# A change to a kernel

A Trainium2 kernel in raw Bass. Each change is traced through the code before it is run; then its result is given, and at the end why.

## The kernel

This version passes the check below.

~~~python
from contextlib import ExitStack
import concourse.bass as bass
from concourse import mybir
from concourse.alu_op_type import AluOpType as ALU
P = 128
F32 = mybir.dt.float32
BF16 = mybir.dt.bfloat16
I32 = mybir.dt.int32
U32 = mybir.dt.uint32
ACT = mybir.ActivationFunctionType
AX_X = mybir.AxisListType.X
LN_EPS = 1e-5
def adaln_moe_kernel(nc, x, ids, w1rw, w2b2, lang_vecs, shared_w, expert_w, out):
    S, B, H = x.shape
    A1, L, _ = w2b2.shape
    A = A1 - 1
    E = expert_w.shape[1]
    K2 = 2
    FF = K2 * P
    T = B * S
    assert S == P and H == P and shared_w.shape[1] == 2 * FF + K2 * H
    GROUPS = 2
    GB = B // GROUPS
    OVER = (T - P) // P
    TILES = E + OVER
    RARE = 4
    FIRST, KEPT, USED = 0, E, 2 * E
    AGAIN = 2 * E + 1
    ALL = AGAIN + E
    COUNT = ALL + 1
    ROW = H + 1
    NO_TOKEN = 4 * T
    slots_x = nc.dram_tensor("slots_x", (TILES * P, ROW), F32, kind="Internal").ap()
    out_rows = out.rearrange("b s h -> (b s) h")
    with ExitStack() as ctx:
        def sb(name, shape, dt=F32):
            return ctx.enter_context(nc.sbuf_tensor(name, shape, dt))
        def sem(name):
            return ctx.enter_context(nc.semaphore(name))
        bank = [ctx.enter_context(nc.psum_tensor(f"bank{i}", [P, 512], F32)) for i in range(8)]
        ident = sb("ident", [P, P])
        tri = sb("tri", [P, P], BF16)
        ones = sb("ones", [P, P], BF16)
        rev = sb("rev", [P, E])
        home = sb("home", [P, E])
        from_first = sb("from_first", [E, ALL], BF16)
        from_all = sb("from_all", [E, E + 1], BF16)
        behind = sb("behind", [1, E], BF16)
        thresholds = sb("thresholds", [E, OVER])
        bounds = sb("bounds", [1, OVER, E - 1])
        steps = sb("steps", [1, OVER])
        warm = sb("warm", [P, P], BF16)
        eps = sb("eps", [P, 1])
        lang_no = sb("lang_no", [P, 1])
        empty_row = sb("empty_row", [P, ROW])
        x_tok = sb("x_tok", [P, B, H])
        ids_sb = sb("ids_sb", [L, B], I32)
        w1_rw = sb("w1_rw", [P, L * A + E])
        w1_all = w1_rw[:, 0:L * A].rearrange("p (l a) -> p l a", l=L)
        rw = w1_rw[:, L * A:L * A + E]
        w2_all = sb("w2_all", [A + 1, L, H])
        vec_rows = sb("vec_rows", [L, A + 2 * H])
        sh_w = sb("sh_w", [P, 2 * FF + K2 * H])
        ex_w = sb("ex_w", [P, E, 2 * FF + K2 * H])
        lang_hot = sb("lang_hot", [L, B])
        params = sb("params", [P, 3 * B])
        w1_sel = sb("w1_sel", [P, B, A])
        xT = sb("xT", [P, B, S])
        hT = sb("hT", [A + 1, B, S])
        stats = sb("stats", [P, B, 6])
        mv = sb("mv", [P, B, 2])
        std = sb("std", [P, B])
        rstd = sb("rstd", [P, B])
        z_bias = sb("z_bias", [P, B])
        z = sb("z", [P, B, H])
        nT = sb("nT", [P, B, S])
        top = sb("top", [P, B])
        half_tanh = sb("half_tanh", [P, B])
        score = sb("score", [P, B])
        is_top = sb("is_top", [P, B, E])
        ranked = sb("ranked", [P, B, E])
        first = sb("first", [P, B])
        hot = sb("hot", [P, B, E], BF16)
        over_k = sb("over_k", [E, OVER])
        over_n = sb("over_n", [E, GROUPS], BF16)
        home_hot = sb("home_hot", [P, B, E])
        near = sb("near", [P, B, E])
        at_home = sb("at_home", [P, B, E])
        at_near = sb("at_near", [P, GB, E])
        beyond = sb("beyond", [P, GB, E])
        far = sb("far", [P, GB, E])
        at_last = sb("at_last", [P, B, E])
        place_hot = sb("place_hot", [P, B, E])
        table = sb("table", [P, AGAIN])
        slot = sb("slot", [P, B], U32)
        starts = sb("starts", [1, E])
        starts_kept = sb("starts_kept", [1, E])
        past = sb("past", [1, OVER, 2, E - 1])
        past_sum = sb("past_sum", [1, OVER])
        own = sb("own", [1, OVER])
        over_ex_f = sb("over_ex_f", [1, OVER])
        over_size = sb("over_size", [1, 1], I32)
        over_ex = sb("over_ex", [1, OVER], I32)
        x_rows = sb("x_rows", [P, B, ROW])
        sg = sb("sg", [P, 2, 512])
        hs = sb("hs", [P, K2, T])
        r_rows = sb("r_rows", [P, B, H])
        slot_x = sb("slot_x", [P, TILES, ROW])
        exT = sb("exT", [P, 2, P])
        eg = sb("eg", [P, 2, FF])
        eh = sb("eh", [P, 3, FF])
        ehT = sb("ehT", [P, 2, K2, P])
        y = sb("y", [P, TILES, H])
        x_in = [sem(f"x_in{i}") for i in range(GROUPS)]
        ids_in, vec_in, w1_in, w2_in = sem("ids_in"), sem("vec_in"), sem("w1_in"), sem("w2_in")
        sh_in, ex_in = sem("sh_in"), sem("ex_in")
        pool_const, dve_const, warm_set = sem("pool_const"), sem("dve_const"), sem("warm_set")
        lang_hot_done, params_ps, params_done = sem("lang_hot_done"), sem("params_ps"), sem("params_done")
        w1_even, w1_odd = sem("w1_even"), sem("w1_odd")
        xT_ps, xT_act, xT_dve = sem("xT_ps"), sem("xT_act"), sem("xT_dve")
        hT_ps, hT_act, hT_dve, v_ps = sem("hT_ps"), sem("hT_act"), sem("hT_dve"), sem("v_ps")
        stats_done, mv_done, std_done = sem("stats_done"), sem("mv_done"), sem("std_done")
        rstd_done, z_bias_done = sem("rstd_done"), sem("z_bias_done")
        z_act, z_dve, zT_ps, nT_act, nT_dve = sem("z_act"), sem("z_dve"), sem("zT_ps"), sem("nT_act"), sem("nT_dve")
        logits_ps, top_done, tanh_done, score_done = sem("logits_ps"), sem("top_done"), sem("tanh_done"), sem("score_done")
        is_top_done, ranked_done, first_done, hot_done = sem("is_top_done"), sem("ranked_done"), sem("first_done"), sem("hot_done")
        score_pool = sem("score_pool")
        count_ps, over_n_done, pos_ps, shift_ps = sem("count_ps"), sem("over_n_done"), sem("pos_ps"), sem("shift_ps")
        home_hot_done, place_hot_done, at_home_done = sem("home_hot_done"), sem("place_hot_done"), sem("at_home_done")
        table_done, near_done, at_near_done = sem("table_done"), sem("near_done"), sem("at_near_done")
        beyond_done, far_done, at_last_done, slot_done = sem("beyond_done"), sem("far_done"), sem("at_last_done"), sem("slot_done")
        starts_step, over_ex_done = sem("starts_step"), sem("over_ex_done")
        n_ps, scaled = sem("n_ps"), sem("scaled")
        fill_x, x_out, r_out = sem("fill_x"), sem("x_out"), sem("r_out")
        sg_ps, su_ps, sg_done, hs_done = sem("sg_ps"), sem("su_ps"), sem("sg_done"), sem("hs_done")
        sd_ps, r_done = sem("sd_ps"), sem("r_done")
        PIECES = [(E, E + 1), (E + 1, E + RARE), (0, 3), (3, E), (E + RARE, TILES)]
        slot_x_in = [sem(f"slot_x_in{i}") for i in range(len(PIECES))]
        class Run:
            def __init__(self, name, tiles):
                self.tiles = tiles
                self.n = len(tiles)
                self.over = sum(t >= E for t in tiles)
                self.exT_ps, self.exT_done = sem(f"{name}_exT_ps"), sem(f"{name}_exT_done")
                self.gu_ps, self.eg_done, self.eh_done = sem(f"{name}_gu_ps"), sem(f"{name}_eg_done"), sem(f"{name}_eh_done")
                self.ehT_ps, self.ehT_done = sem(f"{name}_ehT_ps"), sem(f"{name}_ehT_done")
                self.y_ps, self.y_done, self.y_out = sem(f"{name}_y_ps"), sem(f"{name}_y_done"), sem(f"{name}_y_out")
        rare = Run("rare", list(range(E + RARE, TILES)))
        main = Run("main", list(range(E, E + RARE)) + list(range(E)))
        def rare_in_use(engine):
            engine.wait_ge(over_ex_done, 2)
            return engine.value_load(over_size[0:1, 0:1], min_val=0, max_val=P * OVER) > P * RARE
        def piece_of(j):
            return next(i for i, (a, b) in enumerate(PIECES) if a <= j < b)
        WARM, VEC = 4, 5
        N_ROWS, NUM, TABLE = 6, 2, 3
        X_T = (0, 1, 0, 0)
        SH_BANKS = [(0, 1), (7, 5)]
        SH_Y = (4, 6, 2, 7)
        EX_X, EX_GU, EX_H, EX_Y = (2, 5), (0, 1), (4, 7), (3, 6)
        def pair(g, odd):
            return slice(g * GB + odd, (g + 1) * GB, 2)
        PAIRS = (0, 2, 1, 3, 4, 6, 5, 7)
        def pair_no(b):
            return 2 * (b // GB) + b % 2 + 1
        def h_place(b):
            at = (b % GB) // 2
            return bank[6 + b % 2][0:A, at * S:(at + 1) * S]
        def v_place(b):
            at = (b % GB) // 2
            return bank[(2, 3, 4, 5)[2 * (b // GB) + b % 2]][:, at * H:(at + 1) * H]
        def z_place(b):
            return bank[(0, 1, 6, 7, 7, 5, 4, 2)[b]][:, 0:S]
        numbers_ps = bank[NUM][:, 0:GB * E]
        def sh_y_place(b):
            return bank[SH_Y[b % len(SH_Y)]][:, 0:H]
        HT_ACT = (0, 2, 4, 6, 5, 7)
        HT_DVE = (1, 3)
        NT_DVE = (0, 4, 6)
        NT_ACT = (1, 2, 3, 5, 7)
        def relu_done(b):
            return (hT_dve, HT_DVE.index(b) + 1) if b in HT_DVE else (hT_act, HT_ACT.index(b) + 1)
        Z_ORDER = (0, 1, 2, 3, 4, 6, 5, 7)
        def zT_ready(b):
            return zT_ps, Z_ORDER.index(b) + 1
        def z_done(b):
            return (z_act if b % 2 else z_dve, b // 2 + 1)
        def nT_done(b):
            return (nT_dve, NT_DVE.index(b) + 1) if b in NT_DVE else (nT_act, NT_ACT.index(b) + 1)
        def load_numbers(engine, row, n, high):
            values = []
            for i in range(0, n, 4):
                regs = [engine.alloc_register(f"{row.name}_{k}") for k in range(i, min(i + 4, n))]
                engine.reg_load(regs, row[0:1, i:i + len(regs)])
                values += [engine.snap(r, min_val=0, max_val=high) for r in regs]
            return values
        block = ctx.enter_context(nc.Block())
        @block.sync
        def _(sp):
            sp.dma_start(x_tok[:, 0:GB, :], x[:, 0:GB, :]).then_inc(x_in[0], 16)
            sp.dma_start(vec_rows[:], lang_vecs).then_inc(vec_in, 16)
            sp.dma_start(w2_all[:], w2b2).then_inc(w2_in, 16)
            sp.dma_start(sh_w[:], shared_w).then_inc(sh_in, 16)
            sp.wait_ge(dve_const, 3)
            sp.dma_start(slots_x.rearrange("(j p) w -> p j w", p=P),
                         empty_row[:].unsqueeze(1).to_broadcast([P, TILES, ROW])).then_inc(fill_x, 16)
            sp.dma_start(ex_w[:, 0:E // 2, :], expert_w[:, 0:E // 2, :]).then_inc(ex_in, 16)
            sp.dma_start(ex_w[:, E // 2:E, :], expert_w[:, E // 2:E, :]).then_inc(ex_in, 16)
            sp.wait_ge(x_out, 16 * B)
            for i, (a, b) in enumerate(PIECES):
                sp.dma_start(slot_x[:, a:b, :], slots_x[a * P:b * P, :].rearrange("(j p) w -> p j w", p=P)
                             ).then_inc(slot_x_in[i], 16)
            for g in range(GROUPS):
                sp.wait_ge(r_done, (g + 1) * GB)
                sp.dma_start(out[g * GB:(g + 1) * GB].rearrange("b s h -> s b h"), r_rows[:, g * GB:(g + 1) * GB, :]
                             ).then_inc(r_out, 16)
            sp.wait_ge(slot_x_in[-1], 16)
            with sp.If(rare_in_use(sp)):
                sp.wait_ge(rare.y_out, 16 * rare.n)
            sp.wait_ge(main.y_out, 16 * main.n)
        @block.gpsimd
        def _(pool):
            nc.gpsimd.memset(ident[:], 0.0).then_inc(pool_const, 1)
            pool.wait_ge(pool_const, 1)
            nc.gpsimd.affine_select(out=ident[:], in_=ident[:], compare_op=ALU.not_equal, fill=1.0, base=0,
                                    pattern=[[-1, P]], channel_multiplier=1).then_inc(pool_const, 1)
            nc.gpsimd.iota(lang_no[:], [[0, 1]], base=0, channel_multiplier=1,
                           allow_small_or_imprecise_dtypes=True).then_inc(pool_const, 1)
            pool.wait_ge(ids_in, 16)
            lang = load_numbers(nc.gpsimd, ids_sb, B, L - 1)
            pool.wait_ge(w1_in, 16)
            for b in range(0, B, 2):
                nc.gpsimd.tensor_copy(w1_sel[:, b:b + 1, :], w1_all[:, bass.ds(lang[b], 1), :]).then_inc(w1_even, 1)
            nc.gpsimd.memset(tri[:], 1.0).then_inc(pool_const, 1)
            nc.gpsimd.memset(from_first[:, FIRST:E], float(P)).then_inc(pool_const, 1)
            nc.gpsimd.memset(from_first[:, KEPT:KEPT + E], 0.0).then_inc(pool_const, 1)
            nc.gpsimd.memset(from_first[:, USED:USED + 1], float(P)).then_inc(pool_const, 1)
            nc.gpsimd.memset(from_first[:, AGAIN:ALL], -float(P)).then_inc(pool_const, 1)
            nc.gpsimd.memset(from_all[:], float(P)).then_inc(pool_const, 1)
            pool.wait_ge(pool_const, 9)
            nc.gpsimd.affine_select(out=tri[:], in_=tri[:], compare_op=ALU.is_gt, fill=0.0, base=0,
                                    pattern=[[1, P]], channel_multiplier=-1).then_inc(pool_const, 1)
            nc.gpsimd.affine_select(out=from_first[:, FIRST:E], in_=from_first[:, FIRST:E], compare_op=ALU.is_gt,
                                    fill=0.0, base=0, pattern=[[1, E]], channel_multiplier=-1).then_inc(pool_const, 1)
            nc.gpsimd.affine_select(out=from_first[:, KEPT:KEPT + E], in_=from_first[:, KEPT:KEPT + E],
                                    compare_op=ALU.not_equal, fill=float(P), base=0, pattern=[[1, E]],
                                    channel_multiplier=-1).then_inc(pool_const, 1)
            nc.gpsimd.affine_select(out=from_first[:, AGAIN:ALL], in_=from_first[:, AGAIN:ALL], compare_op=ALU.is_gt,
                                    fill=float(P), base=0, pattern=[[1, E]], channel_multiplier=-1).then_inc(pool_const, 1)
            pool.wait_ge(pool_const, 13)
            nc.gpsimd.affine_select(out=from_first[:, AGAIN:ALL], in_=from_first[:, AGAIN:ALL],
                                    compare_op=ALU.not_equal, fill=0.0, base=0, pattern=[[1, E]],
                                    channel_multiplier=-1).then_inc(pool_const, 1)
            nc.gpsimd.affine_select(out=from_all[:], in_=from_all[:], compare_op=ALU.is_gt, fill=0.0, base=0,
                                    pattern=[[1, E + 1]], channel_multiplier=-1).then_inc(pool_const, 1)
            nc.gpsimd.iota(rev[:], [[-1, E]], base=E, channel_multiplier=0,
                           allow_small_or_imprecise_dtypes=True).then_inc(pool_const, 1)
            nc.gpsimd.iota(home[:], [[P, E]], base=0, channel_multiplier=0,
                           allow_small_or_imprecise_dtypes=True).then_inc(pool_const, 1)
            nc.gpsimd.iota(behind[:], [[-P, E]], base=P * (E - 1), channel_multiplier=0,
                           allow_small_or_imprecise_dtypes=True).then_inc(pool_const, 1)
            nc.gpsimd.iota(thresholds[:], [[P, OVER]], base=P, channel_multiplier=0,
                           allow_small_or_imprecise_dtypes=True).then_inc(pool_const, 1)
            nc.gpsimd.iota(bounds[:], [[P, OVER], [-P, E - 1]], base=P * (E - 2), channel_multiplier=0,
                           allow_small_or_imprecise_dtypes=True).then_inc(pool_const, 1)
            nc.gpsimd.iota(steps[:], [[P, OVER]], base=0, channel_multiplier=0,
                           allow_small_or_imprecise_dtypes=True).then_inc(pool_const, 1)
            nc.gpsimd.iota(x_rows[:, :, H].bitcast(I32), [[P, B]], base=0, channel_multiplier=1).then_inc(pool_const, 1)
            pool.wait_ge(tanh_done, 1)
            nc.gpsimd.tensor_scalar(score[:, 0:GB], half_tanh[:, 0:GB], 0.5, 0.5, ALU.mult, ALU.add
                                    ).then_inc(score_pool, 1)
            pool.wait_ge(pool_const, 22)
            pool.wait_ge(fill_x, 16)
            for b in range(B):
                pool.wait_ge(slot_done, b // GB + 1)
                pool.wait_ge(scaled, b + 1)
                nc.gpsimd.indirect_dma_start(
                    out=slots_x, out_offset=bass.IndirectOffsetOnAxis(ap=slot[:, b:b + 1], axis=0),
                    in_=x_rows[:, b, :], in_offset=None).then_inc(x_out, 16)
            def tiles_out(run):
                pool.wait_ge(r_out, 16 * GROUPS)
                for i, tile in enumerate(run.tiles):
                    pool.wait_ge(slot_x_in[piece_of(tile)], 16)
                    pool.wait_ge(run.y_done, i + 1)
                    nc.gpsimd.indirect_dma_start(
                        out=out_rows,
                        out_offset=bass.IndirectOffsetOnAxis(ap=slot_x[:, tile, H:H + 1].bitcast(U32), axis=0),
                        in_=y[:, tile, :], in_offset=None, bounds_check=T - 1, oob_is_err=False,
                        compute_op=ALU.add).then_inc(run.y_out, 16)
            with nc.gpsimd.If(rare_in_use(nc.gpsimd)):
                tiles_out(rare)
            tiles_out(main)
        @block.tensor
        def _(pe):
            def keep_warm(bk, n, blocks=4):
                for _ in range(n):
                    nc.tensor.matmul(bank[bk][:, 0:blocks * P], warm[:], warm[:].unsqueeze(1).to_broadcast([P, blocks, P]),
                                     start=True, stop=True)
            def turn_tokens(g):
                pe.wait_ge(x_in[g], 16)
                for b in range(g * GB, (g + 1) * GB):
                    half = 2 * g + (b % GB) // 2
                    at = b % 2 if g == 0 else b % GB
                    last = nc.tensor.transpose(bank[X_T[half]][:, at * S:(at + 1) * S], x_tok[:, b, :], ident[:])
                    if b % 2:
                        last.then_inc(xT_ps, 1)
            def start_v(g):
                for odd in range(2):
                    nc.tensor.matmul(bank[2 + 2 * g + odd][:, 0:2 * H], ident[:], x_tok[:, pair(g, odd), :],
                                     start=True, stop=False, skip_group_check=True)
            def adapter_down(g):
                for b in PAIRS[g * GB:(g + 1) * GB]:
                    if g:
                        pe.wait_ge(xT_act, 2)
                    else:
                        pe.wait_ge(xT_act if b < 2 else xT_dve, 1)
                    pe.wait_ge(w1_odd if b % 2 else w1_even, b // 2 + 1)
                    last = nc.tensor.matmul(h_place(b), w1_sel[:, b, :], xT[:, b, :], start=True, stop=True)
                    if b % GB >= 2:
                        last.then_inc(hT_ps, 1)
            def adapter_up(b):
                pe.wait_ge(*relu_done(b))
                last = nc.tensor.matmul(v_place(b), hT[:, b, :], w2_all[:, bass.ds(lang[b], 1), :], start=False,
                                        stop=(b % GB >= 2), skip_group_check=True)
                if b % GB >= 2:
                    last.then_inc(v_ps, 1)
            def turn_z(b):
                pe.wait_ge(*z_done(b))
                if b == 5:
                    pe.wait_ge(*z_done(7))
                if b == 7:
                    pe.wait_ge(place_hot_done, 1)
                nc.tensor.transpose(z_place(b), z[:, b, :], ident[:]).then_inc(zT_ps, 1)
            pe.wait_ge(warm_set, 1)
            keep_warm(WARM, 4)
            pe.wait_ge(ids_in, 16)
            lang = load_numbers(nc.tensor, ids_sb, B, L - 1)
            keep_warm(WARM, 3)
            pe.wait_ge(pool_const, 2)
            turn_tokens(0)
            start_v(0)
            pe.wait_ge(vec_in, 16)
            pe.wait_ge(lang_hot_done, 1)
            nc.tensor.matmul(bank[VEC][0:A, 0:B], vec_rows[:, 0:A], lang_hot[:], start=True, stop=True)
            nc.tensor.matmul(bank[VEC][:, B:2 * B], vec_rows[:, A:A + H], lang_hot[:], start=True, stop=True)
            nc.tensor.matmul(bank[VEC][:, 2 * B:3 * B], vec_rows[:, A + H:A + 2 * H], lang_hot[:], start=True, stop=True
                             ).then_inc(params_ps, 1)
            adapter_down(0)
            turn_tokens(1)
            pe.wait_ge(w2_in, 16)
            pe.wait_ge(dve_const, 1)
            for b in PAIRS[0:GB]:
                adapter_up(b)
            adapter_down(1)
            pe.wait_ge(params_done, 2)
            start_v(1)
            for b in PAIRS[GB:B]:
                adapter_up(b)
            keep_warm(1, 2)
            for b in range(GB):
                turn_z(b)
            def router(g):
                for b in range(g * GB, (g + 1) * GB):
                    pe.wait_ge(*nT_done(b))
                for b in range(g * GB, (g + 1) * GB):
                    last = nc.tensor.matmul(numbers_ps[:, (b % GB) * E:(b % GB + 1) * E], nT[:, b, :], rw,
                                            start=True, stop=True)
                last.then_inc(logits_ps, 1)
            def shared_up(i, u, first=0, end=GB):
                g, k = i // K2, i % K2
                if i >= 2:
                    pe.wait_ge(hs_done, i - 1)
                last = nc.tensor.matmul(bank[SH_BANKS[k][u]][:, first * S:end * S],
                                        sh_w[:, u * FF + k * P:u * FF + (k + 1) * P],
                                        nT[:, g * GB + first:g * GB + end, :], start=True, stop=True)
                if end == GB:
                    last.then_inc(su_ps if u else sg_ps, 1)
            def shared_down(b):
                pe.wait_ge(hs_done, K2 * (b // GB + 1))
                if b == 2:
                    pe.wait_ge(place_hot_done, 2)
                if b == 3:
                    pe.wait_ge(sg_done, 2 * K2)
                if b >= len(SH_Y):
                    pe.wait_ge(r_done, b - len(SH_Y) + 1)
                for k in range(K2):
                    last = nc.tensor.matmul(sh_y_place(b), hs[:, k, b * S:(b + 1) * S],
                                            sh_w[:, 2 * FF + k * H:2 * FF + (k + 1) * H],
                                            start=(k == 0), stop=(k == K2 - 1))
                last.then_inc(sd_ps, 1)
            def turn_n(g):
                if g:
                    pe.wait_ge(scaled, GB)
                for b in range(g * GB, (g + 1) * GB):
                    last = nc.tensor.transpose(bank[N_ROWS][:, (b % GB) * H:(b % GB + 1) * H], nT[:, b, :], ident[:])
                last.then_inc(n_ps, 1)
            def count(g):
                pe.wait_ge(hot_done, g + 1)
                for b in range(g * GB, (g + 1) * GB):
                    last = nc.tensor.matmul(bank[TABLE][0:E, COUNT:COUNT + 1], hot[:, b, :], ones[:, 0:1],
                                            start=False, stop=False, skip_group_check=True)
                last.then_inc(count_ps, 1)
            def places(g):
                at = numbers_ps
                nc.tensor.matmul(at, tri[:], hot[:, g * GB:(g + 1) * GB, :], start=True, stop=False,
                                 skip_group_check=True)
                for b in range((g + 1) * GB - 1):
                    after = max(b + 1, g * GB) - g * GB
                    last = nc.tensor.matmul(at[:, after * E:GB * E], ones[:],
                                            hot[:, b:b + 1, :].to_broadcast([P, GB - after, E]),
                                            start=False, stop=(b == (g + 1) * GB - 2), skip_group_check=True)
                last.then_inc(pos_ps, 1)
            keep_warm(TABLE, 2)
            router(0)
            turn_n(0)
            pe.wait_ge(sh_in, 16)
            shared_up(0, 0, 0, 2)
            pe.wait_ge(pool_const, 22)
            pe.wait_ge(dve_const, 4)
            nc.tensor.matmul(bank[TABLE][:, FIRST:FIRST + E], ones[0:1, :], behind[:], start=True, stop=False,
                             skip_group_check=True)
            count(0)
            places(0)
            pe.wait_ge(over_n_done, 1)
            nc.tensor.matmul(bank[TABLE][:, 0:ALL], over_n[:, 0:1].to_broadcast([E, P]), from_first[:], start=False, stop=False,
                             skip_group_check=True).then_inc(shift_ps, 1)
            shared_up(0, 0, 2, 4)
            shared_up(0, 1)
            for b in Z_ORDER[GB:B]:
                turn_z(b)
            router(1)
            turn_n(1)
            shared_up(1, 0)
            pe.wait_ge(table_done, 1)
            count(1)
            places(1)
            shared_up(1, 1, 0, 2)
            pe.wait_ge(over_n_done, 2)
            nc.tensor.matmul(bank[TABLE][:, AGAIN:ALL + 1], over_n[:, 1:2].to_broadcast([E, P]), from_all[:], start=False,
                             stop=True, skip_group_check=True).then_inc(shift_ps, 1)
            shared_up(1, 1, 2, 4)
            for i in range(K2, 2 * K2):
                shared_up(i, 0)
                shared_up(i, 1)
            pe.wait_ge(scaled, B)
            for b in range(B):
                shared_down(b)
            rare_used = rare_in_use(nc.tensor)
            expert = load_numbers(nc.tensor, over_ex, OVER, E - 1)
            def expert_tiles(run, expert):
                def turn_x(i):
                    pe.wait_ge(slot_x_in[piece_of(run.tiles[i])], 16)
                    if i >= 2:
                        pe.wait_ge(run.exT_done, i - 1)
                    nc.tensor.transpose(bank[EX_X[i % 2]][:, 0:P], slot_x[:, run.tiles[i], 0:H], ident[:]
                                        ).then_inc(run.exT_ps, 1)
                def gate_up(i):
                    pe.wait_ge(run.exT_done, i + 1)
                    if i >= 2:
                        pe.wait_ge(run.eh_done, i - 1)
                    if i < run.over:
                        last = nc.tensor.matmul(bank[EX_GU[i % 2]][:], exT[:, i % 2, :],
                                                ex_w[:, bass.ds(expert[i], 1), 0:2 * FF], start=True, stop=True)
                    else:
                        for k in range(2 * K2):
                            last = nc.tensor.matmul(bank[EX_GU[i % 2]][:, k * P:(k + 1) * P],
                                                    ex_w[:, expert[i], k * P:(k + 1) * P], exT[:, i % 2, :],
                                                    start=True, stop=True)
                    last.then_inc(run.gu_ps, 1)
                def turn_h(i):
                    pe.wait_ge(run.eh_done, i + 1)
                    if i >= 2:
                        pe.wait_ge(run.ehT_done, i - 1)
                    for k in range(K2):
                        last = nc.tensor.transpose(bank[EX_H[i % 2]][:, k * P:(k + 1) * P],
                                                   eh[:, i % 3, k * P:(k + 1) * P], ident[:])
                    last.then_inc(run.ehT_ps, 1)
                def down(i):
                    if i < run.over:
                        pe.wait_ge(run.ehT_done, i + 1)
                    else:
                        pe.wait_ge(run.eh_done, i + 1)
                    if i >= 2:
                        pe.wait_ge(run.y_done, i - 1)
                    for k in range(K2):
                        hidden = ehT[:, i % 2, k, :] if i < run.over else eh[:, i % 3, k * P:(k + 1) * P]
                        last = nc.tensor.matmul(bank[EX_Y[i % 2]][:, 0:H], hidden,
                                                ex_w[:, bass.ds(expert[i], 1), 2 * FF + k * H:2 * FF + (k + 1) * H],
                                                start=(k == 0), stop=(k == K2 - 1))
                    last.then_inc(run.y_ps, 1)
                turn_x(0)
                for i in range(run.n + 2):
                    if i + 1 < run.n:
                        turn_x(i + 1)
                    if i - 2 >= run.over:
                        down(i - 2)
                    if i < run.n:
                        gate_up(i)
                    if 0 <= i - 2 < run.over:
                        down(i - 2)
                    if 1 <= i <= run.over:
                        turn_h(i - 1)
            pe.wait_ge(r_done, B)
            pe.wait_ge(ex_in, 32)
            with nc.tensor.If(rare_used):
                expert_tiles(rare, expert[RARE:])
                pe.wait_ge(rare.y_done, rare.n)
            expert_tiles(main, expert[:RARE] + list(range(E)))
        @block.scalar
        def _(act):
            act.dma_start(ids_sb[:], ids.rearrange("(a b) -> a b", a=1).to_broadcast([L, B])).then_inc(ids_in, 16)
            act.dma_start(w1_rw[:], w1rw).then_inc(w1_in, 16)
            act.dma_start(x_tok[:, GB:B, :], x[:, GB:B, :]).then_inc(x_in[1], 16)
            act.wait_ge(warm_set, 2)
            nc.scalar.activation(std[:, 0:1], eps[:], ACT.Sqrt)
            def relu(b):
                act.wait_ge(hT_ps, pair_no(b))
                nc.scalar.activation(hT[0:A, b, :], h_place(b), ACT.Relu, bias=params[0:A, b:b + 1]
                                     ).then_inc(hT_act, 1)
            def deviation(g):
                act.wait_ge(mv_done, (g + 1) * GB)
                nc.scalar.activation(std[:, g * GB:(g + 1) * GB], mv[:, g * GB:(g + 1) * GB, 1], ACT.Sqrt, bias=eps[:]
                                     ).then_inc(std_done, 1)
            def normalize(b):
                act.wait_ge(z_bias_done, b // GB + 1)
                nc.scalar.activation(z[:, b, :], v_place(b), ACT.Identity, scale=rstd[:, b:b + 1],
                                     bias=z_bias[:, b:b + 1]).then_inc(z_act, 1)
            def affine(b):
                act.wait_ge(*zT_ready(b))
                nc.scalar.activation(nT[:, b, :], z_place(b), ACT.Identity, scale=params[:, B + b:B + b + 1],
                                     bias=params[:, 2 * B + b:2 * B + b + 1]).then_inc(nT_act, 1)
            def half_tanhs(g):
                act.wait_ge(top_done, g + 1)
                nc.scalar.activation(half_tanh[:, g * GB:(g + 1) * GB], top[:, g * GB:(g + 1) * GB], ACT.Tanh, scale=0.5
                                     ).then_inc(tanh_done, 1)
            def gate_silu(i):
                act.wait_ge(sg_ps, i + 1)
                if i >= 2:
                    act.wait_ge(hs_done, i - 1)
                nc.scalar.activation(sg[:, i % 2, :], bank[SH_BANKS[i % K2][0]][:], ACT.Silu).then_inc(sg_done, 1)
            def scale_rows(b):
                act.wait_ge(n_ps, b // GB + 1)
                act.wait_ge(score_done if b // GB else score_pool, 1)
                nc.scalar.activation(x_rows[:, b, 0:H], bank[N_ROWS][:, (b % GB) * H:(b % GB + 1) * H],
                                     ACT.Copy, scale=score[:, b:b + 1]).then_inc(scaled, 1)
            act.wait_ge(xT_ps, 1)
            nc.scalar.activation(xT[:, 0:2, :], bank[X_T[0]][:, 0:2 * S], ACT.Copy).then_inc(xT_act, 1)
            act.wait_ge(params_done, 1)
            relu(0)
            relu(2)
            act.wait_ge(xT_ps, 4)
            nc.scalar.activation(xT[:, GB:B, :], bank[X_T[2]][:], ACT.Copy).then_inc(xT_act, 1)
            for b in PAIRS[GB:B]:
                relu(b)
            deviation(0)
            normalize(1)
            normalize(3)
            act.wait_ge(params_done, 2)
            affine(1)
            affine(2)
            affine(3)
            deviation(1)
            act.wait_ge(std_done, GROUPS)
            nc.scalar.activation(half_tanh[:, B - 1:B], eps[:], ACT.Silu)
            half_tanhs(0)
            normalize(5)
            normalize(7)
            scale_rows(0)
            affine(5)
            affine(7)
            for b in range(1, GB):
                scale_rows(b)
            gate_silu(0)
            half_tanhs(1)
            for b in range(GB, B):
                scale_rows(b)
            for i in range(1, 2 * K2):
                gate_silu(i)
            def expert_tiles(run):
                def x_evacuate(i):
                    act.wait_ge(run.exT_ps, i + 1)
                    if i >= 2:
                        act.wait_ge(run.gu_ps, i - 1)
                    nc.scalar.activation(exT[:, i % 2, :], bank[EX_X[i % 2]][:, 0:P], ACT.Copy).then_inc(run.exT_done, 1)
                def h_evacuate(i):
                    act.wait_ge(run.ehT_ps, i + 1)
                    if i >= 2:
                        act.wait_ge(run.y_ps, i - 1)
                    nc.scalar.activation(ehT[:, i % 2, :, :], bank[EX_H[i % 2]][:, 0:FF], ACT.Copy).then_inc(run.ehT_done, 1)
                x_evacuate(0)
                for i in range(run.n + 1):
                    if i + 1 < run.n:
                        x_evacuate(i + 1)
                    if i < run.n:
                        act.wait_ge(run.gu_ps, i + 1)
                        if i >= 2:
                            act.wait_ge(run.eh_done, i - 1)
                        nc.scalar.activation(eg[:, i % 2, :], bank[EX_GU[i % 2]][:, 0:FF], ACT.Silu
                                             ).then_inc(run.eg_done, 1)
                    if 1 <= i <= run.over:
                        h_evacuate(i - 1)
            with nc.scalar.If(rare_in_use(nc.scalar)):
                expert_tiles(rare)
                act.wait_ge(rare.eh_done, rare.n)
            expert_tiles(main)
        @block.vector
        def _(dve):
            nc.vector.memset(warm[:], 0.0).then_inc(warm_set, 1)
            nc.vector.memset(eps[:], LN_EPS).then_inc(warm_set, 1)
            nc.vector.memset(hT[A:A + 1, :, :], 1.0).then_inc(dve_const, 1)
            nc.vector.memset(empty_row[:], 0.0).then_inc(dve_const, 1)
            dve.wait_ge(dve_const, 2)
            nc.vector.memset(empty_row[:, H:ROW].bitcast(I32), NO_TOKEN).then_inc(dve_const, 1)
            nc.vector.memset(ones[:], 1.0).then_inc(dve_const, 1)
            dve.wait_ge(ids_in, 16)
            dve.wait_ge(pool_const, 3)
            nc.vector.tensor_scalar(lang_hot[:], ids_sb[:], lang_no[0:L, :], None, ALU.is_equal).then_inc(lang_hot_done, 1)
            lang = load_numbers(nc.vector, ids_sb, B, L - 1)
            dve.wait_ge(w1_in, 16)
            def select_w1(b):
                nc.vector.tensor_copy(w1_sel[:, b:b + 1, :], w1_all[:, bass.ds(lang[b], 1), :]).then_inc(w1_odd, 1)
            def relu(b):
                dve.wait_ge(hT_ps, pair_no(b))
                nc.vector.tensor_scalar(hT[0:A, b, :], h_place(b), params[0:A, b:b + 1], 0.0,
                                        ALU.add, ALU.max).then_inc(hT_dve, 1)
            def statistics(b):
                dve.wait_ge(v_ps, pair_no(b))
                nc.vector.bn_stats(stats[:, b, :], v_place(b)).then_inc(stats_done, 1)
            def mean_var(b):
                dve.wait_ge(stats_done, PAIRS.index(b) + 1)
                nc.vector.bn_aggr(mv[:, b, :], stats[:, b, :]).then_inc(mv_done, 1)
            def deviation(g):
                dve.wait_ge(std_done, g + 1)
                nc.vector.reciprocal(rstd[:, g * GB:(g + 1) * GB], std[:, g * GB:(g + 1) * GB]).then_inc(rstd_done, 1)
            def bias_of_z(g):
                dve.wait_ge(rstd_done, g + 1)
                nc.vector.scalar_tensor_tensor(out=z_bias[:, g * GB:(g + 1) * GB], in0=mv[:, g * GB:(g + 1) * GB, 0],
                                               scalar=-1.0, in1=rstd[:, g * GB:(g + 1) * GB],
                                               op0=ALU.mult, op1=ALU.mult).then_inc(z_bias_done, 1)
            def normalize(b):
                dve.wait_ge(rstd_done, b // GB + 1)
                nc.vector.tensor_scalar(z[:, b, :], v_place(b), mv[:, b, 0:1], rstd[:, b:b + 1],
                                        ALU.subtract, ALU.mult).then_inc(z_dve, 1)
            def affine(b):
                dve.wait_ge(*zT_ready(b))
                dve.wait_ge(params_done, 2)
                nc.vector.tensor_scalar(nT[:, b, :], z_place(b), params[:, B + b:B + b + 1],
                                        params[:, 2 * B + b:2 * B + b + 1], ALU.mult, ALU.add).then_inc(nT_dve, 1)
            select_w1(1)
            select_w1(3)
            dve.wait_ge(xT_ps, 2)
            nc.vector.tensor_copy(xT[:, 2:GB, :], bank[X_T[1]][:, 0:2 * S]).then_inc(xT_dve, 1)
            dve.wait_ge(params_ps, 1)
            nc.vector.tensor_copy(params[0:A, 0:B], bank[VEC][0:A, 0:B]).then_inc(params_done, 1)
            select_w1(5)
            select_w1(7)
            dve.wait_ge(params_done, 1)
            relu(1)
            relu(3)
            nc.vector.tensor_copy(params[:, B:3 * B], bank[VEC][:, B:3 * B]).then_inc(params_done, 1)
            for b in PAIRS[0:GB]:
                statistics(b)
            for b in PAIRS[0:GB]:
                mean_var(b)
            deviation(0)
            normalize(0)
            bias_of_z(0)
            normalize(2)
            affine(0)
            for b in PAIRS[GB:B]:
                statistics(b)
            for b in PAIRS[GB:B]:
                mean_var(b)
            def shared_hidden(i):
                g, k = i // K2, i % K2
                dve.wait_ge(sg_done, i + 1)
                dve.wait_ge(su_ps, i + 1)
                nc.vector.tensor_tensor(hs[:, k, g * GB * S:(g + 1) * GB * S], sg[:, i % 2, :], bank[SH_BANKS[k][1]][:],
                                        ALU.mult).then_inc(hs_done, 1)
            def residual(b):
                dve.wait_ge(sd_ps, b + 1)
                nc.vector.tensor_tensor(r_rows[:, b, :], sh_y_place(b), x_tok[:, b, :], ALU.add).then_inc(r_done, 1)
            def of(g, t):
                return t[:, g * GB:(g + 1) * GB]
            def numbers(g):
                return numbers_ps.rearrange("p (b e) -> p b e", b=GB)
            def every_batch(row):
                return row.unsqueeze(1).to_broadcast([P, GB, E])
            def find_top(g):
                dve.wait_ge(logits_ps, g + 1)
                nc.vector.tensor_reduce(of(g, top), numbers(g), AX_X, ALU.max).then_inc(top_done, 1)
            def find_is_top(g):
                dve.wait_ge(top_done, g + 1)
                nc.vector.tensor_tensor(of(g, is_top), numbers(g), of(g, top).unsqueeze(2).to_broadcast([P, GB, E]),
                                        ALU.is_equal).then_inc(is_top_done, 1)
            def find_ranked(g):
                dve.wait_ge(is_top_done, g + 1)
                nc.vector.tensor_tensor(of(g, ranked), of(g, is_top), every_batch(rev[:]), ALU.mult).then_inc(ranked_done, 1)
            def find_first(g):
                dve.wait_ge(ranked_done, g + 1)
                nc.vector.tensor_reduce(of(g, first), of(g, ranked), AX_X, ALU.max).then_inc(first_done, 1)
            def find_hot(g):
                dve.wait_ge(first_done, g + 1)
                nc.vector.tensor_tensor(of(g, hot), of(g, ranked), of(g, first).unsqueeze(2).to_broadcast([P, GB, E]),
                                        ALU.is_equal).then_inc(hot_done, 1)
            def find_over_n(g):
                dve.wait_ge(count_ps, g + 1)
                if g:
                    dve.wait_ge(over_n_done, g)
                nc.vector.tensor_scalar(over_k[:], thresholds[:], bank[TABLE][0:E, COUNT:COUNT + 1], None, ALU.is_lt,
                                        ALU.add, accum_out=over_n[:, g:g + 1]).then_inc(over_n_done, 1)
            def find_home_hot(g):
                dve.wait_ge(hot_done, g + 1)
                nc.vector.tensor_tensor(of(g, home_hot), of(g, hot), every_batch(home[:]), ALU.mult).then_inc(home_hot_done, 1)
            def find_place_hot(g):
                dve.wait_ge(pos_ps, g + 1)
                nc.vector.tensor_tensor(of(g, place_hot), numbers(g), of(g, hot), ALU.mult).then_inc(place_hot_done, 1)
            def find_at_home(g):
                dve.wait_ge(home_hot_done, g + 1)
                dve.wait_ge(place_hot_done, g + 1)
                nc.vector.tensor_tensor(of(g, at_home), of(g, place_hot), of(g, home_hot), ALU.add).then_inc(at_home_done, 1)
            def find_slot(g):
                dve.wait_ge(at_last_done, g + 1)
                with nc.allow_low_precision(reason="whole numbers below 2**11"):
                    nc.vector.tensor_reduce(of(g, slot), of(g, at_last), AX_X, ALU.add).then_inc(slot_done, 1)
            dve.wait_ge(pool_const, 22)
            find_top(0)
            find_is_top(0)
            find_ranked(0)
            find_first(0)
            find_hot(0)
            deviation(1)
            find_home_hot(0)
            find_over_n(0)
            find_place_hot(0)
            bias_of_z(1)
            find_at_home(0)
            dve.wait_ge(shift_ps, 1)
            nc.vector.scalar_tensor_tensor(out=of(0, near), in0=of(0, place_hot), scalar=float(P),
                                           in1=every_batch(bank[TABLE][:, FIRST:FIRST + E]),
                                           op0=ALU.is_ge, op1=ALU.mult).then_inc(near_done, 1)
            dve.wait_ge(near_done, 1)
            dve.wait_ge(at_home_done, 1)
            nc.vector.tensor_tensor(of(0, at_last), of(0, near), of(0, at_home), ALU.add).then_inc(at_last_done, 1)
            find_slot(0)
            nc.vector.tensor_copy(table[:], bank[TABLE][:, 0:AGAIN]).then_inc(table_done, 1)
            normalize(4)
            normalize(6)
            affine(4)
            affine(6)
            shared_hidden(0)
            find_top(1)
            find_is_top(1)
            find_ranked(1)
            find_first(1)
            find_hot(1)
            find_home_hot(1)
            find_over_n(1)
            find_place_hot(1)
            dve.wait_ge(tanh_done, 2)
            nc.vector.tensor_scalar(of(1, score), of(1, half_tanh), 0.5, 0.5, ALU.mult, ALU.add).then_inc(score_done, 1)
            dve.wait_ge(place_hot_done, 2)
            dve.wait_ge(table_done, 1)
            nc.vector.tensor_tensor(beyond[:], of(1, place_hot), every_batch(table[:, KEPT:KEPT + E]), ALU.subtract
                                    ).then_inc(beyond_done, 1)
            nc.vector.scalar_tensor_tensor(out=of(1, near), in0=of(1, place_hot), scalar=float(P),
                                           in1=every_batch(table[:, FIRST:FIRST + E]),
                                           op0=ALU.is_ge, op1=ALU.mult).then_inc(near_done, 1)
            find_at_home(1)
            dve.wait_ge(beyond_done, 1)
            dve.wait_ge(shift_ps, 2)
            nc.vector.scalar_tensor_tensor(out=far[:], in0=beyond[:], scalar=float(P),
                                           in1=every_batch(bank[TABLE][:, AGAIN:AGAIN + E]),
                                           op0=ALU.is_ge, op1=ALU.mult).then_inc(far_done, 1)
            dve.wait_ge(near_done, 2)
            dve.wait_ge(at_home_done, 2)
            nc.vector.tensor_tensor(at_near[:], of(1, near), of(1, at_home), ALU.add).then_inc(at_near_done, 1)
            dve.wait_ge(far_done, 1)
            dve.wait_ge(at_near_done, 1)
            nc.vector.tensor_tensor(of(1, at_last), far[:], at_near[:], ALU.add).then_inc(at_last_done, 1)
            find_slot(1)
            shared_hidden(1)
            nc.vector.tensor_tensor(starts_kept[:], table[0:1, FIRST:E], table[0:1, KEPT:KEPT + E], ALU.add
                                    ).then_inc(starts_step, 1)
            nc.vector.tensor_tensor(past[:, :, 0, :], table[0:1, 1:E].unsqueeze(1).to_broadcast([1, OVER, E - 1]),
                                    bounds[:], ALU.is_le).then_inc(starts_step, 1)
            nc.vector.tensor_scalar(own[:], steps[:], table[0:1, USED:USED + 1], float(E - 1), ALU.is_ge, ALU.mult
                                    ).then_inc(starts_step, 1)
            dve.wait_ge(starts_step, 3)
            nc.vector.tensor_tensor(starts[:], starts_kept[:], bank[TABLE][0:1, AGAIN:ALL], ALU.add).then_inc(starts_step, 1)
            dve.wait_ge(starts_step, 4)
            nc.vector.tensor_tensor(past[:, :, 1, :], starts[:, 1:E].unsqueeze(1).to_broadcast([1, OVER, E - 1]),
                                    bounds[:], ALU.is_le).then_inc(starts_step, 1)
            dve.wait_ge(starts_step, 5)
            nc.vector.tensor_reduce(past_sum[:], past[:].rearrange("p j k e -> p j (k e)"), AX_X, ALU.add
                                    ).then_inc(starts_step, 1)
            dve.wait_ge(starts_step, 6)
            nc.vector.tensor_tensor(over_ex_f[:], past_sum[:], own[:], ALU.subtract).then_inc(starts_step, 1)
            nc.vector.tensor_copy(over_size[:], bank[TABLE][0:1, ALL:ALL + 1]).then_inc(over_ex_done, 1)
            dve.wait_ge(starts_step, 7)
            nc.vector.tensor_copy(over_ex[:], over_ex_f[:]).then_inc(over_ex_done, 1)
            shared_hidden(2)
            shared_hidden(3)
            for b in range(B):
                residual(b)
            def expert_tiles(run):
                def gated(i):
                    dve.wait_ge(run.eg_done, i + 1)
                    if i >= 3:
                        dve.wait_ge(run.ehT_ps if i - 3 < run.over else run.y_ps, i - 2)
                    nc.vector.tensor_tensor(eh[:, i % 3, :], eg[:, i % 2, :], bank[EX_GU[i % 2]][:, FF:2 * FF],
                                            ALU.mult).then_inc(run.eh_done, 1)
                def y_copy(i):
                    dve.wait_ge(run.y_ps, i + 1)
                    nc.vector.tensor_copy(y[:, run.tiles[i], :], bank[EX_Y[i % 2]][:, 0:H]).then_inc(run.y_done, 1)
                for i in range(run.n + 2):
                    if i >= 2:
                        y_copy(i - 2)
                    if i < run.n:
                        gated(i)
            with nc.vector.If(rare_in_use(nc.vector)):
                expert_tiles(rare)
            expert_tiles(main)
def kernel(**inputs):
    import numpy as _np
    import concourse.bacc as _bacc
    from concourse import mybir as _mybir
    from concourse.bass_utils import run_bass_kernel_spmd as _run
    a = {name: _np.asarray(value) for name, value in inputs.items()}
    L, H, A = a["L0_cond_W1"].shape
    E, _, FF = a["L0_ffn_expert_gate"].shape
    down = a["L0_ffn_expert_down"].reshape(E, FF // H, H, H).transpose(2, 0, 1, 3).reshape(H, E, FF // H * H)
    packed = {
        "x": a["x"].transpose(1, 0, 2),
        "ids": a["itok_B_0_8"],
        "w1rw": _np.concatenate([a["L0_cond_W1"].transpose(1, 0, 2).reshape(H, L * A), a["L0_ffn_router_w"].T], axis=1),
        "w2b2": _np.concatenate([a["L0_cond_W2"].transpose(1, 0, 2), a["L0_cond_b2"][None]], axis=0),
        "lang_vecs": _np.concatenate([a["L0_cond_b1"], a["L0_cond_gamma"], a["L0_cond_beta"]], axis=1),
        "shared_w": _np.concatenate([a["L0_ffn_shared_gate"], a["L0_ffn_shared_up"],
                                     a["L0_ffn_shared_down"].reshape(FF // H, H, H).transpose(1, 0, 2).reshape(H, FF)],
                                    axis=1),
        "expert_w": _np.concatenate([a["L0_ffn_expert_gate"].transpose(1, 0, 2),
                                     a["L0_ffn_expert_up"].transpose(1, 0, 2), down], axis=2),
    }
    nc = _bacc.Bacc("TRN2", target_bir_lowering=False, num_devices=1)
    arrays, args = {}, []
    for name, value in packed.items():
        value = _np.ascontiguousarray(value)
        arrays[f"in_{name}_dram"] = value
        args.append(nc.dram_tensor(f"in_{name}_dram", value.shape, _mybir.dt.from_np(value.dtype), kind="ExternalInput").ap())
    out = nc.dram_tensor("out_dram", a["x"].shape, _mybir.dt.float32, kind="ExternalOutput").ap()
    adaln_moe_kernel(nc, *args, out)
    r = _run(nc, [arrays], core_ids=[0])
    return r.results[0]["out_dram"]
~~~

## The check

Each version is built for the chip and then run in the instruction-level simulator with its race detector on. The run must end, and the outputs must be finite and agree with the reference within bounds. A version can fail by a data race, a semaphore race, a deadlock, NaN or inf, wrong values, a read of memory that it has not written, or a refusal by the build. The simulator fills memory that was never written with NaN and refuses most reads of bytes that still belong to an earlier tile. The race detector takes semaphore waits and drains, with what follows from them, as order. Queue order serves between TensorE's matmuls and transposes, except in the row-tile case below; on another engine it does not order a compute instruction's write after an earlier compute instruction's read, whatever the distance. It also counts as data races, when nothing orders them, two engines on one PSUM bank and 32-partition quadrant, reads included; two matmuls from different row tiles of one tiling mode into one bank and quadrant; and two Pool instructions in which different Q7 cores both read or both write the same 16 partitions, the cores being counted from each operand's start partition. A wait on an engine's compute instruction covers its earlier compute instructions. Most reads of SBUF or PSUM bytes last written under another tensor's name are refused, padding included.

## Change 1, to the kernel above

~~~diff
--- before.py
+++ after.py
@@ -134,7 +134,7 @@
         fill_x, x_out, r_out = sem("fill_x"), sem("x_out"), sem("r_out")
         sg_ps, su_ps, sg_done, hs_done = sem("sg_ps"), sem("su_ps"), sem("sg_done"), sem("hs_done")
         sd_ps, r_done = sem("sd_ps"), sem("r_done")
-        PIECES = [(E, E + 1), (E + 1, E + RARE), (0, 3), (3, E), (E + RARE, TILES)]
+        PIECES = [*((E + i, E + i + 1) for i in range(RARE)), *((i, i + 2) for i in range(0, E, 2)), (E + RARE, TILES)]
         slot_x_in = [sem(f"slot_x_in{i}") for i in range(len(PIECES))]
         class Run:
             def __init__(self, name, tiles):
@@ -170,7 +170,7 @@
             at = (b % GB) // 2
             return bank[(2, 3, 4, 5)[2 * (b // GB) + b % 2]][:, at * H:(at + 1) * H]
         def z_place(b):
-            return bank[(0, 1, 6, 7, 7, 5, 4, 2)[b]][:, 0:S]
+            return bank[(0, 1, 6, 7, 2, 5, 4, 7)[b]][:, 0:S]
         numbers_ps = bank[NUM][:, 0:GB * E]
         def sh_y_place(b):
             return bank[SH_Y[b % len(SH_Y)]][:, 0:H]
@@ -198,12 +198,14 @@
         @block.sync
         def _(sp):
             sp.dma_start(x_tok[:, 0:GB, :], x[:, 0:GB, :]).then_inc(x_in[0], 16)
-            sp.dma_start(vec_rows[:], lang_vecs).then_inc(vec_in, 16)
+            sp.dma_start(x_tok[:, GB:B, :], x[:, GB:B, :]).then_inc(x_in[1], 16)
             sp.dma_start(w2_all[:], w2b2).then_inc(w2_in, 16)
+            sp.wait_ge(x_in[1], 16)
             sp.dma_start(sh_w[:], shared_w).then_inc(sh_in, 16)
             sp.wait_ge(dve_const, 3)
             sp.dma_start(slots_x.rearrange("(j p) w -> p j w", p=P),
                          empty_row[:].unsqueeze(1).to_broadcast([P, TILES, ROW])).then_inc(fill_x, 16)
+            sp.wait_ge(sh_in, 16)
             sp.dma_start(ex_w[:, 0:E // 2, :], expert_w[:, 0:E // 2, :]).then_inc(ex_in, 16)
             sp.dma_start(ex_w[:, E // 2:E, :], expert_w[:, E // 2:E, :]).then_inc(ex_in, 16)
             sp.wait_ge(x_out, 16 * B)
@@ -328,17 +330,16 @@
                 pe.wait_ge(*z_done(b))
                 if b == 5:
                     pe.wait_ge(*z_done(7))
-                if b == 7:
+                if b == 4:
                     pe.wait_ge(place_hot_done, 1)
                 nc.tensor.transpose(z_place(b), z[:, b, :], ident[:]).then_inc(zT_ps, 1)
             pe.wait_ge(warm_set, 1)
-            keep_warm(WARM, 4)
-            pe.wait_ge(ids_in, 16)
-            lang = load_numbers(nc.tensor, ids_sb, B, L - 1)
-            keep_warm(WARM, 3)
+            keep_warm(WARM, 7)
             pe.wait_ge(pool_const, 2)
             turn_tokens(0)
             start_v(0)
+            pe.wait_ge(ids_in, 16)
+            lang = load_numbers(nc.tensor, ids_sb, B, L - 1)
             pe.wait_ge(vec_in, 16)
             pe.wait_ge(lang_hot_done, 1)
             nc.tensor.matmul(bank[VEC][0:A, 0:B], vec_rows[:, 0:A], lang_hot[:], start=True, stop=True)
@@ -362,7 +363,6 @@
             def router(g):
                 for b in range(g * GB, (g + 1) * GB):
                     pe.wait_ge(*nT_done(b))
-                for b in range(g * GB, (g + 1) * GB):
                     last = nc.tensor.matmul(numbers_ps[:, (b % GB) * E:(b % GB + 1) * E], nT[:, b, :], rw,
                                             start=True, stop=True)
                 last.then_inc(logits_ps, 1)
@@ -510,7 +510,7 @@
         def _(act):
             act.dma_start(ids_sb[:], ids.rearrange("(a b) -> a b", a=1).to_broadcast([L, B])).then_inc(ids_in, 16)
             act.dma_start(w1_rw[:], w1rw).then_inc(w1_in, 16)
-            act.dma_start(x_tok[:, GB:B, :], x[:, GB:B, :]).then_inc(x_in[1], 16)
+            act.dma_start(vec_rows[:], lang_vecs).then_inc(vec_in, 16)
             act.wait_ge(warm_set, 2)
             nc.scalar.activation(std[:, 0:1], eps[:], ACT.Sqrt)
             def relu(b):
@@ -563,13 +563,12 @@
             act.wait_ge(std_done, GROUPS)
             nc.scalar.activation(half_tanh[:, B - 1:B], eps[:], ACT.Silu)
             half_tanhs(0)
+            for b in range(GB):
+                scale_rows(b)
             normalize(5)
             normalize(7)
-            scale_rows(0)
             affine(5)
             affine(7)
-            for b in range(1, GB):
-                scale_rows(b)
             gate_silu(0)
             half_tanhs(1)
             for b in range(GB, B):
@@ -748,7 +747,6 @@
             normalize(6)
             affine(4)
             affine(6)
-            shared_hidden(0)
             find_top(1)
             find_is_top(1)
             find_ranked(1)
@@ -779,6 +777,7 @@
             dve.wait_ge(at_near_done, 1)
             nc.vector.tensor_tensor(of(1, at_last), far[:], at_near[:], ALU.add).then_inc(at_last_done, 1)
             find_slot(1)
+            shared_hidden(0)
             shared_hidden(1)
             nc.vector.tensor_tensor(starts_kept[:], table[0:1, FIRST:E], table[0:1, KEPT:KEPT + E], ALU.add
                                     ).then_inc(starts_step, 1)
~~~

### Trace

1. Hunks in order.
 - `PIECES` goes from 5 ranges to RARE single-tile ranges, then pairs over `range(0, E, 2)`, then the rare range. This touches `slot_x_in`, the reload DMAs and `piece_of`.
 - `z_place`: batch 4 moves from bank 7 to bank 2, and batch 7 from bank 2 to bank 7.
 - SP: the second half of `x_tok` replaces `vec_rows`. New waits are `x_in[1]` before `sh_w` and `sh_in` before `ex_w`.
 - `turn_z`: the `place_hot_done` wait moves from b 7 to b 4.
 - PE start: seven warm matmuls together; `ids_in` and the `lang` load come after `start_v(0)`.
 - `router`: the second loop header is removed, so waits and matmuls alternate.
 - ACT: `vec_rows` DMA replaces the x DMA, and `scale_rows(0..3)` all precede `normalize(5)`.
 - DVE: `shared_hidden(0)` moves from before `find_top(1)` to after `find_slot(1)`.

2. Pieces. B=8 (PAIRS), S=P=128, so T=1024 and OVER=7. E is set by inputs that are not printed; 8 is taken, giving TILES=15. The pieces are (8,9),(9,10),(10,11),(11,12),(0,2),(2,4),(4,6),(6,8),(12,15), nine in all, covering 0..14 once. `slot_x_in` is built by `len(PIECES)`, and each semaphore gets a single increment of 16. First main tile 8 gives piece 0, tile 3 gives piece 5, last tile 7 gives piece 7, rare tile 12 gives piece 8. PE and Pool both wait by `piece_of(tile)`, and `slot_x_in[-1]` is still the rare piece. An odd E would make the last pair overlap tile E; the deciding value is left out, and nothing printed points to an odd E. Four more semaphores on roughly a hundred stay under the 256 on the core, of which some are reserved.

3. Bank 2, batch 4. Could the transpose for b=4 overwrite group 0's numbers? Readers of bank 2 in group 0 are `find_top(0)`, `find_is_top(0)` and `find_place_hot(0)`, all on DVE. `if b == 4: pe.wait_ge(place_hot_done, 1)` waits on the last of them, and that covers the earlier two. Z_ORDER puts 4 first in group 1. `find_at_home(0)` reads SBUF only. The earlier contents, `v_place(0)` and `v_place(2)`, were released by `z_done(0)` and `z_done(2)` in the first turns. Nothing unordered remains here.

4. Bank 2, the interleaved router. In `router(1)` the first matmul writes columns 0:E of bank 2 after only `nT_done(4)`. Who still reads bank 2? Just `affine(4)` on DVE, and `nT_done(4)` is (`nT_dve`, 2), exactly its increment. Batches 6, 5, 7 lie in banks 4, 5, 7, so their affines may run beside the matmuls. In the first group, `router(0)` begins after `nT_dve` >= 1. z batches 0..3 lie in banks 0, 1, 6, 7, and `v_place(2)` was already released by `turn_z(2)`. Each matmul is `start=True, stop=True` with no accumulation, so clearing bits in the bank harms nothing. `last` is the final b's matmul and increments `logits_ps` once per group, giving 1 and 2.

5. Bank 7, batch 7. Its prior users are `h_place` odd and `z_place(3)`. `affine(3)` on ACT is covered by `nT_done(3)` in `router(0)`, and the relus by the `relu_done` waits in `adapter_up`. After `turn_z(7)` the reader is `affine(7)`. The next PE writer is `shared_up(1, 0)`, gate bank 7, which follows `router(1)` and its wait `nT_done(7)`. Dropping the place_hot wait at b 7 concerned bank 2 only. `shared_down(3)` on bank 7 waits `sg_done` >= 4.

6. Loads. `x_in[0]` and `x_in[1]` each have one DMA. `turn_tokens(1)` waits `x_in[1]`, and `start_v(1)` comes later. `vec_in` is raised by the ACT-issued DMA and awaited by PE before the VEC matmuls. SP's wait on `x_in[1]` depends only on its own DMA issued above, and so does the `sh_in` wait. `dve_const` >= 3 comes from DVE memsets that wait on nothing from SP, so no cycle forms. `ex_in` still reaches 32.

7. PE start. `turn_tokens(0)` needs `ident` (`pool_const` >= 2) and `x_in[0]`; both waits precede it. `start_v(0)` writes banks 2 and 3, untouched by the warm matmuls in bank 4. `lang` is first used in `adapter_up`, well after its load, and the load follows `pe.wait_ge(ids_in, 16)`. Pool and DVE have their own `ids_in` waits.

8. ACT order: could `scale_rows(1..3)` before `normalize(5)` deadlock? They need `n_ps` >= 1 and `score_pool` >= 1. `turn_n(0)` follows `router(0)`, which needs nT 0..3, and ACT's 1, 2, 3 were issued earlier. `score_pool` needs `tanh_done` >= 1, from `half_tanhs(0)` above. Pool's queue before that holds only constants, `ids_in` and `w1_in`. So the four complete, then `normalize(5)` and `normalize(7)` wait `z_bias_done` 2, issued by DVE after `find_place_hot(0)`. That needs PE's `places(0)`, which needs nothing further from ACT. PE's `turn_z(5)` waits then resolve. `turn_n(1)` into bank 6 waits `scaled` >= 4, now reached earlier; the bank has no other reader.

9. DVE: `shared_hidden(0)` late. It reads bank 1 and `sg[:, 0]`. The next writer of bank 1 is `shared_up(2, 1)`; `shared_up(2, 0)` before it waits `hs_done` >= 1. `gate_silu(2)` overwrites `sg[:, 0]` only after `hs_done` >= 1. `sg_done` 1 is already needed by it, which also covers bank 0. Does anything ahead of `find_slot(1)` need `hs_done`? PE reaches `count(1)`, `places(1)`, the second shift and `shared_up(1, 1)` with i at most 1, so no hs wait. ACT runs `gate_silu(0)` with i=0, then `half_tanhs(1)` on `top_done` 2, so DVE's `tanh_done` 2 is met. `scale_rows(4..7)` wait `score_done` 1, which DVE issues before its slot work. `gate_silu(1)` follows, then `shared_hidden(1)` gets `sg_done` 2 and `su_ps` 2. No cycle.

10. Did the removed `shared_hidden(0)` position order neighbours? Group 1's DVE writes go to the second halves, or to `beyond`, `far` and `at_near`, which group 0 does not use; `over_k` is reused behind `over_n_done` 1, and `table` reads wait `table_done`. The dummy Silu write to `half_tanh[:, 7]` is followed by `half_tanhs(1)`, whose `top_done` 2 depends on `affine(7)`, a later ACT instruction. Ordered.

11. Bank collisions. The Trainium skill's PSUM page counts two engines on one bank and quadrant, reads included. In the changed window DVE reads bank 2 (z4) and 4, ACT reads 6, 5, 7, and PE writes 4, 5, 7, 2 in turn, each behind the release named above. ACT's `normalize(7)` and `turn_z(5)` on bank 5 are separated by `z_done(7)`.

12. Weighing: no fault found. The riskiest access is `router(1)`'s first matmul into bank 2 beside `affine(4)`; `pe.wait_ge(*nT_done(b))` closes it, and `place_hot_done` at b 4 closes the transpose before it. Arithmetic is unchanged, so the values should agree. A pass is forecast.

Verdict before the run: it passes the check (chance of passing: 93 in 100).

### Result

The version passed the check. It also gave the right result on a Trainium2 chip.

## Why change 1 passed

A near version failed with a data race:

~~~text
PsumBankConflict: PSUM bank conflict (core 0): Activation READ(bank2) and the earlier PE WRITE(bank2) both use PSUM bank 2, partitions 0-31, and nothing orders them: the earlier instruction is PE instruction #72 and engine Activation is only synchronized with PE instructions through #71.
Prior Instruction I-502 :  PE Matmult wait:S[nT_dve]>=2 out=[dt.float32@bank2_set:[[512, 128], [1, 8]]] in=[dt.float32@w1_rw_set+320:[[328, 128], [1, 8]], dt.float32@nT_set+512:[[1024, 128], [1, 128]]] start_tensor_calc=True stop_tensor_calc=True tile_size=(128, 128) tile_position=(0, 0) 
[cut]
~~~

From that version to this one:

~~~diff
--- before.py
+++ after.py
@@ -171,5 +171,5 @@
             return bank[(2, 3, 4, 5)[2 * (b // GB) + b % 2]][:, at * H:(at + 1) * H]
         def z_place(b):
-            return bank[(0, 1, 6, 7, 7, 5, 4, 2)[b]][:, 0:S]
+            return bank[(0, 1, 6, 7, 2, 5, 4, 7)[b]][:, 0:S]
         numbers_ps = bank[NUM][:, 0:GB * E]
         def sh_y_place(b):
@@ -331,5 +331,5 @@
                 if b == 5:
                     pe.wait_ge(*z_done(7))
-                if b == 7:
+                if b == 4:
                     pe.wait_ge(place_hot_done, 1)
                 nc.tensor.transpose(z_place(b), z[:, b, :], ident[:]).then_inc(zT_ps, 1)
~~~

The weak spot is `router(1)` after its second loop header went: each matmul into bank 2 now follows only the waits for its own batch and the batches before it. The first one, for batch 4, waits `nT_dve` >= 2, since `NT_DVE = (0, 4, 6)`. It is safe only if no later batch's z still sits in bank 2.

In the near version `z_place(7)` was bank 2. `affine(7)` on ACT could still be reading it while that first matmul wrote numbers there. The message shows this pair: PE Matmult I-502, `wait:S[nT_dve]>=2`, against an Activation read of bank 2, likely `affine(7)`.

`return bank[(0, 1, 6, 7, 2, 5, 4, 7)[b]][:, 0:S]` gives bank 2 to batch 4, whose reader raises exactly the count awaited, and puts batch 7 in bank 7. `if b == 4:` moves the `place_hot_done` wait to the transpose that now overwrites group 0's numbers. The starting kernel kept batch 7 in bank 2 safely, because all four `nT_done` waits, batch 7's included, preceded any router matmul. The deciding rule, two engines on one bank and quadrant unordered, is in the message and in the Trainium skill's PSUM page, which reports wrong data and an error on the chip.

The trace in hindsight. The forecast was right. Step 4 decided it, with step 3 for the transpose of batch 4.

Step 11's "PE writes 4, 5, 7, 2 in turn" holds only from batch 6 on, with the router's write as the last: `Z_ORDER` ends 4, 6, 5, 7, so the transposes use banks 2, 4, 5, 7, and the router then writes bank 2. Its "each behind the release named above" is false for bank 4: no step names that release, which is `z_done(6)` in `turn_z(6)`. Step 8 is false in "the bank has no other reader": relus of even batches, `affine(2)` and `residual(1)` also read bank 6, though none is pending there. Its "holds only constants, `ids_in` and `w1_in`" omits four `tensor_copy` into `w1_sel`.

Step 2 guessed E as 8. The message's `[1, 8]` output agrees, which settles the doubt over an odd E.

To carry over. When a loop of waits is merged with the matmuls behind it, check that the first matmul's PSUM bank holds no operand whose reader is covered only by a later trip's wait.
